# A change to a kernel

A Trainium2 kernel in Tile for eight cores. Each change is traced through the code before it is run; then its result is given, and at the end why.

## The inputs

From the reference program:

~~~python
kernel_name = 'mk_seq_preln_d1_jaxref_r8_30e4da'
_drawn_inputs = setup_float32
def setup_float32(seed: int=0):
    np.random.seed(seed)
    _w = jnp.asarray
    def _L0_attn_setup():
        import math
        import jax, jax.numpy as jnp
        import numpy as np
        N_EMBD = 128
        N_HEAD = 16
        HEAD_DIM = N_EMBD // N_HEAD
        key = jax.random.key(0)
        k1, k2, k3, k4, k5 = jax.random.split(key, 5)
        B, T, C = (1, 512, N_EMBD)
        s = 1.0 / math.sqrt(C)
        return {'x': jax.random.normal(k1, (B, T, C), dtype=jnp.float32), 'w_qkv': jax.random.normal(k2, (C, 3 * C), dtype=jnp.float32) * s, 'b_qkv': jnp.zeros((3 * C,), dtype=jnp.float32), 'w_proj': jax.random.normal(k3, (C, C), dtype=jnp.float32) * s, 'b_proj': jnp.zeros((C,), dtype=jnp.float32)}
    _L0_attn_in = _L0_attn_setup()
    def _L0_ffn_setup():
        import jax, jax.numpy as jnp
        import numpy as np
        B, S, D, H, E = (4, 256, 128, 512, 8)
        THRESHOLD = 0.5
        key = jax.random.key(0)
        ks = jax.random.split(key, 7)
        s_in = 1.0 / np.sqrt(D)
        s_h = 1.0 / np.sqrt(H)
        return {'x': jax.random.normal(ks[0], (B, S, D), dtype=jnp.float32), 'Wg': jax.random.uniform(ks[1], (D, E), jnp.float32, -s_in, s_in), 'bg': jax.random.uniform(ks[2], (E,), jnp.float32, -s_in, s_in), 'W1': jax.random.uniform(ks[3], (E, D, H), jnp.float32, -s_in, s_in), 'b1': jax.random.uniform(ks[4], (E, H), jnp.float32, -s_in, s_in), 'W2': jax.random.uniform(ks[5], (E, H, D), jnp.float32, -s_h, s_h), 'b2': jax.random.uniform(ks[6], (E, D), jnp.float32, -s_h, s_h)}
    _L0_ffn_in = _L0_ffn_setup()
    _d = {'L0_attn_x': _L0_attn_in['x'], 'L0_attn_w_qkv': _L0_attn_in['w_qkv'], 'L0_attn_b_qkv': _L0_attn_in['b_qkv'], 'L0_attn_w_proj': _L0_attn_in['w_proj'], 'L0_attn_b_proj': _L0_attn_in['b_proj'], 'L0_ffn_Wg': _L0_ffn_in['Wg'], 'L0_ffn_bg': _L0_ffn_in['bg'], 'L0_ffn_W1': _L0_ffn_in['W1'], 'L0_ffn_b1': _L0_ffn_in['b1'], 'L0_ffn_W2': _L0_ffn_in['W2'], 'L0_ffn_b2': _L0_ffn_in['b2']}
    _x0 = _d['L0_attn_x']
    _d['L0_attn_x'] = jax.random.normal(jax.random.fold_in(jax.random.key(0), 1), (8, 512, 128), dtype=_x0.dtype)
    del _x0
    return _d
def setup_float32(seed=0):
    import zlib
    import numpy as np
    out = dict(_drawn_inputs(seed))
    spreads = {'L0_attn_b_qkv': (0.0, 0.1), 'L0_attn_b_proj': (0.0, 0.1)}
    factors = {}
    for name, (base, spread) in spreads.items():
        noise = np.random.default_rng([zlib.crc32(name.encode()), seed]).standard_normal(out[name].shape)
        drawn = base * np.exp(spread * noise) if base else spread * noise
        out[name] = jnp.asarray(drawn.astype(out[name].dtype))
    for name, factor in factors.items():
        out[name] = (out[name] * factor).astype(out[name].dtype)
    return out
def setup_inputs():
    return {k: jnp.asarray(v).astype(jnp.bfloat16) for k, v in setup_float32(0).items()}
~~~

## The kernel

This version passes the check below.

~~~python
import concourse.bass as bass
import concourse.tile as tile
from concourse import mybir
FP32 = mybir.dt.float32
BF16 = mybir.dt.bfloat16
U32 = mybir.dt.uint32
ALU = mybir.AluOpType
ACT = mybir.ActivationFunctionType
ENG = mybir.EngineType
GROUPS = [list(range(8))]
EPS = 1e-5
SCALE = 8.0 ** -0.5
def input_shard_spec():
    return {"L0_attn_x": (("core_a", "core_b", "hbm"), None, None)}
def kernel(tc, ins, outs):
    nc = tc.nc
    out = outs[0][:, :, :]
    x_in = ins["L0_attn_x"][0, :, :]
    w_qkv = ins["L0_attn_w_qkv"]
    b_qkv = ins["L0_attn_b_qkv"][:]
    w_proj = ins["L0_attn_w_proj"]
    b_proj = ins["L0_attn_b_proj"][:]
    Wg, bg = ins["L0_ffn_Wg"][:, :], ins["L0_ffn_bg"][:]
    W1, b1 = ins["L0_ffn_W1"][:, :, :], ins["L0_ffn_b1"][:, :]
    W2, b2 = ins["L0_ffn_W2"][:, :, :], ins["L0_ffn_b2"][:, :]
    with (
        tc.sbuf_pool(name="const", bufs=1) as cp,
        tc.psum_pool(name="ps", bufs=1) as pp,
        tc.manual_schedule(engines={ENG.PE, ENG.Activation, ENG.DVE, ENG.Pool, ENG.SP}),
    ):
        V_, G_, A_, P_ = nc.vector, nc.gpsimd, nc.scalar, nc.tensor
        xs = cp.tile([128, 4, 128], BF16, name="xs")
        wr = cp.tile([128, 384], BF16, name="wr")
        rb = cp.tile([128, 384], BF16, name="rb")
        bpb = cp.tile([128, 128], BF16, name="bpb")
        wproj = cp.tile([128, 128], BF16, name="wproj")
        wg = cp.tile([128, 8], BF16, name="wg")
        wg0 = cp.tile([128, 8], BF16, name="wg0")
        w1r = cp.tile([128, 8, 512], BF16, name="w1r")
        rb1 = cp.tile([128, 8, 512], BF16, name="rb1")
        w2 = cp.tile([128, 8, 4, 128], BF16, name="w2")
        b2s = cp.tile([8, 128], BF16, name="b2s")
        zt = cp.tile([8, 512], BF16, name="zt")
        mhalf = cp.tile([128, 4], FP32, name="mhalf")
        dummy = cp.tile([128, 1], FP32, name="dummy")
        ident = cp.tile([128, 128], BF16, name="ident")
        wq = cp.tile([128, 4, 4, 32], BF16, name="wq")
        wk = cp.tile([128, 4, 4, 32], BF16, name="wk")
        wv = cp.tile([128, 16, 9], BF16, name="wv")
        w1 = cp.tile([128, 8, 512], BF16, name="w1")
        xn = cp.tile([128, 4, 128], BF16, name="xn")
        xb = cp.tile([128, 4, 128], FP32, name="xb")
        xnT = [cp.tile([128, 128], BF16, name=f"xnT{b}") for b in range(4)]
        qT = [cp.tile([128, 4, 128], BF16, name=f"qT{b}") for b in range(4)]
        kT = [cp.tile([128, 4, 128], BF16, name=f"kT{b}") for b in range(4)]
        V = [cp.tile([128, 16, 9], BF16, name=f"V{b}") for b in range(4)]
        PT = {(qb, kb): cp.tile([128, 4, 4, 128], BF16, name=f"P{qb}{kb}") for qb in range(4) for kb in range(qb + 1)}
        at = [cp.tile([128, 16, 8], BF16, name=f"at{b}") for b in range(4)]
        x1s = [cp.tile([128, 128], FP32, name=f"x1s{b}") for b in range(4)]
        xn2 = [cp.tile([128, 128], BF16, name=f"xn2{b}") for b in range(4)]
        xT = [cp.tile([128, 128], BF16, name=f"xT{b}") for b in range(4)]
        wt = [cp.tile([128, 8], BF16, name=f"wt{b}") for b in range(4)]
        wT = [cp.tile([8, 128], BF16, name=f"wT{b}") for b in range(4)]
        wB = [cp.tile([128, 8, 128], BF16, name=f"wB{b}") for b in range(4)]
        mine = cp.tile([128, 4, 128], BF16, name="mine")
        xv = x_in.rearrange("(b p) c -> p b c", p=128)
        W1v = W1.rearrange("e d h -> d e h")
        W2v = W2.rearrange("e (p c) d -> p e c d", c=4)
        sy = nc.sync
        sy.dma_start(out=xs[:, 0:1], in_=xv[:, 0:1])
        A_.dma_start(out=wr[1:128], in_=w_qkv[1:128, :])
        sy.dma_start(out=rb[1:128], in_=w_qkv[0:1, :].to_broadcast([127, 384]))
        A_.dma_start(out=wr[0:1], in_=b_qkv.unsqueeze(0))
        sy.dma_start(out=xs[:, 1:4], in_=xv[:, 1:4])
        sy.dma_start(out=bpb[:], in_=b_proj.unsqueeze(0).to_broadcast([128, 128]))
        sy.dma_start(out=wproj[:], in_=w_proj[:, :])
        sy.dma_start(out=w1r[0:1], in_=b1.unsqueeze(0))
        sy.dma_start(out=w1r[1:128, 0:4], in_=W1v[1:128, 0:4])
        sy.dma_start(out=rb1[1:128, 0:4], in_=W1v[0:1, 0:4].to_broadcast([127, 4, 512]))
        sy.dma_start(out=wg[1:128], in_=Wg[1:128, :])
        sy.dma_start(out=wg[0:1], in_=bg.unsqueeze(0))
        sy.dma_start(out=wg0[:], in_=Wg[0:1, :].to_broadcast([128, 8]))
        V_.memset(zt[:].bitcast(U32), 0)
        sy.dma_start(out=rb1[0:1], in_=zt[:])
        sy.dma_start(out=w2[:, 0:4], in_=W2v[:, 0:4])
        sy.dma_start(out=w1r[1:128, 4:8], in_=W1v[1:128, 4:8])
        sy.dma_start(out=rb1[1:128, 4:8], in_=W1v[0:1, 4:8].to_broadcast([127, 4, 512]))
        sy.dma_start(out=b2s[:], in_=b2[:, :])
        sy.dma_start(out=w2[:, 4:8], in_=W2v[:, 4:8])
        V_.memset(wq[:].bitcast(U32), 0)
        V_.memset(wk[:].bitcast(U32), 0)
        V_.memset(wv[:], 0.0)
        V_.memset(wv[0:1, :, 8:9], 1.0)
        V_.memset(rb[0:1].bitcast(U32), 0)
        G_.memset(mhalf[:], -0.5)
        A_.activation(out=dummy[:], in_=mhalf[:, 0:1], func=ACT.Exp)
        G_.memset(ident[:], 0.0)
        G_.affine_select(out=ident[:], in_=ident[:], compare_op=ALU.not_equal, fill=1.0,
                         base=0, pattern=[[-1, 128]], channel_multiplier=1)
        G_.memset(xn[:, :, 0:1], 1.0)
        class Sched:
            LAT = {"PE": {"PE": 0.0, "ACT": 0.19, "DVE": 0.19, "Pool": 0.2},
                   "ACT": {"PE": 0.17, "ACT": 0.13, "DVE": 0.16, "Pool": 0.18},
                   "DVE": {"PE": 0.17, "ACT": 0.17, "DVE": 0.13, "Pool": 0.17},
                   "Pool": {"PE": 0.17, "ACT": 0.17, "DVE": 0.1, "Pool": 0.1}}
            def __init__(self):
                self.ops = {}
                self.banks = {"S": 1, "h": 2, "y": 1, "m": 1}
            def add(self, name, eng, dur, deps, fn, take=None, give=None, at=0.0, prio=0.0, mode=0):
                assert name not in self.ops, name
                self.ops[name] = dict(name=name, eng=eng, dur=dur, deps=deps, fn=fn, take=take, give=give, at=at, prio=prio, mode=mode)
            def run(self, free):
                ops = self.ops
                rank = {}
                users = {n: [] for n in ops}
                for n, o in ops.items():
                    for d in o["deps"]:
                        users[d].append(n)
                def height(n):
                    if n not in rank:
                        o = ops[n]
                        rank[n] = o["dur"] + max([self.LAT[o["eng"]][ops[u]["eng"]] + height(u) for u in users[n]], default=0.0)
                    return rank[n]
                for n in ops:
                    height(n)
                end, order, left = {}, [], dict(ops)
                slots = {t: [0.0] * k for t, k in self.banks.items()}
                held = {}
                mode = 0
                while left:
                    best = None
                    for n, o in left.items():
                        if any(d not in end for d in o["deps"]):
                            continue
                        if o["take"] and not slots[o["take"][0]]:
                            continue
                        t = max([free[o["eng"]], o["at"]] + [end[d] + self.LAT[ops[d]["eng"]][o["eng"]] for d in o["deps"]])
                        if o["take"]:
                            t = max(t, min(slots[o["take"][0]]))
                        if o["eng"] == "PE" and o["mode"] != mode:
                            t += 0.1
                        key = (round(t, 3), -(rank[n] + o["prio"]), n)
                        if best is None or key < best[0]:
                            best = (key, n, t)
                    assert best, ("stuck", list(left))
                    _, n, t = best
                    o = left.pop(n)
                    e = t + o["dur"]
                    end[n] = e
                    free[o["eng"]] = e
                    if o["eng"] == "PE":
                        mode = o["mode"]
                    if o["take"]:
                        tag, key = o["take"]
                        slots[tag].remove(min(slots[tag]))
                        held[tag, key] = True
                    if o["give"]:
                        held.pop(o["give"])
                        slots[o["give"][0]].append(e + 0.17)
                    order.append((t, n))
                self.order, self.end = order, end
                return [ops[n]["fn"] for _, n in sorted(order, key=lambda z: z[0])]
        s = Sched()
        add = s.add
        T = {}
        def tile_ps(key, shape, dt, tag, bufs=1):
            T[key] = pp.tile(shape, dt, name=key[0], tag=tag, bufs=bufs)
            return T[key]
        def tile_sb(key, shape, dt):
            T[key] = cp.tile(shape, dt, name="_".join(map(str, key)))
            return T[key]
        COL = 0.066
        COLD = 0.107
        st = cp.tile([128, 4, 6], FP32, name="st")
        mv = cp.tile([128, 4, 2], FP32, name="mv")
        rs1 = cp.tile([128, 4], FP32, name="rs1")
        def wview(t, lo):
            return t[:, lo:lo + 128].rearrange("p (g i d) -> p g i d", g=4, i=4)
        def vview(t):
            return t[:, 256:384].rearrange("p (h d) -> p h d", d=8)
        WARR, X0, X1 = 3.6, 2.2, 4.0
        add("wq", "DVE", 0.135, [], lambda: V_.tensor_tensor(out=wq[:, :, :, 0:8], in0=wview(wr, 0), in1=wview(rb, 0), op=ALU.subtract), at=WARR, prio=50)
        add("wk", "DVE", 0.135, [], lambda: V_.tensor_tensor(out=wk[:, :, :, 0:8], in0=wview(wr, 128), in1=wview(rb, 128), op=ALU.subtract), at=WARR, prio=49)
        add("wv", "DVE", 0.135, [], lambda: V_.tensor_tensor(out=wv[:, :, 0:8], in0=vview(wr), in1=vview(rb), op=ALU.subtract), at=WARR)
        add("xb", "Pool", 1.1, [], lambda: G_.tensor_tensor(out=xb[:], in0=xs[:], in1=bpb[:].unsqueeze(1).to_broadcast([128, 4, 128]), op=ALU.add), at=8.0)
        def rstd(rs, var):
            G_.tensor_scalar(out=rs, in0=var, scalar1=EPS, scalar2=None, op0=ALU.add)
            G_.tensor_tensor(out=rs, in0=rs, in1=mhalf[:, 0:rs.shape[-1]], op=ALU.pow)
        def ln1(bs, at):
            def stats(b):
                return lambda: V_.bn_stats(out=st[:, b], in_=xs[:, b])
            def aggr(b):
                return lambda: V_.bn_aggr(out=mv[:, b], in_=st[:, b])
            for b in bs:
                add(f"bn{b}", "DVE", 0.2, [], stats(b), at=at)
                add(f"ag{b}", "DVE", 0.075, [f"bn{b}"], aggr(b))
            lo, hi = bs[0], bs[-1] + 1
            add(f"rs{lo}", "Pool", 0.8, [f"ag{b}" for b in bs],
                lambda: rstd(rs1[:, lo:hi], mv[:, lo:hi, 1:2].rearrange("p b o -> p (b o)")))
        ln1([0], X0)
        ln1([1, 2, 3], X1)
        def qkv(b):
            c = 0.107
            src = f"rs{min(b, 1)}"
            add(f"nm{b}", "DVE", 0.22, [src], lambda: V_.tensor_scalar(
                out=xn[:, b, 1:128], in0=xs[:, b, 1:128], scalar1=mv[:, b, 0:1], scalar2=rs1[:, b:b + 1], op0=ALU.subtract, op1=ALU.mult))
            add(f"t{b}", "PE", c, [f"nm{b}"], lambda: P_.transpose(tile_ps(("pt", b), [128, 128], BF16, "m")[:], xn[:, b], ident[:]), take=("m", f"t{b}"))
            if b == 0:
                add(f"xt{b}", "ACT", 0.158, [f"t{b}"], lambda: A_.copy(out=xnT[b][:], in_=T["pt", b][:]), give=("m", f"t{b}"))
            else:
                add(f"xt{b}", "DVE", 0.131, [f"t{b}"], lambda: V_.tensor_copy(out=xnT[b][:], in_=T["pt", b][:]), give=("m", f"t{b}"))
            def mm(w, key):
                def go():
                    p = tile_ps((key, b), [128, 4, 128], FP32, "h", 2)
                    for g in range(4):
                        P_.matmul(p[:, g], w[:, g].rearrange("p i r -> p (i r)"), xnT[b][:], start=True, stop=True)
                return go
            add(f"q{b}", "PE", 4 * c, [f"xt{b}", "wq"], mm(wq, "pq"), take=("h", f"q{b}"))
            add(f"k{b}", "PE", 4 * c, [f"xt{b}", "wk"], mm(wk, "pk"), take=("h", f"k{b}"))
            add(f"qe{b}", "DVE", 0.6, [f"q{b}"], lambda: V_.tensor_copy(out=qT[b][:], in_=T["pq", b][:]), give=("h", f"q{b}"))
            if b in (0, 3):
                add(f"ke{b}", "ACT", 0.48, [f"k{b}"], lambda: A_.copy(out=kT[b][:], in_=T["pk", b][:]), give=("h", f"k{b}"))
            else:
                add(f"ke{b}", "DVE", 0.6, [f"k{b}"], lambda: V_.tensor_copy(out=kT[b][:], in_=T["pk", b][:]), give=("h", f"k{b}"))
            add(f"v{b}", "PE", 0.12, [f"xt{b}", "wv"], lambda: P_.matmul(
                tile_ps(("pv", b), [128, 144], FP32, "y")[:], xnT[b][:], wv[:].rearrange("p h d -> p (h d)"), start=True, stop=True), take=("y", f"v{b}"))
            add(f"ve{b}", "DVE", 0.215, [f"v{b}"], lambda: V_.tensor_copy(
                out=V[b][:].rearrange("p h d -> p (h d)"), in_=T["pv", b][:]), give=("y", f"v{b}"))
        for b in range(4):
            qkv(b)
        def attn(qb, kb):
            u = f"{qb}{kb}"
            P = PT[qb, kb]
            def mm():
                S = tile_ps(("S", qb, kb), [128, 4, 4, 128], FP32, "S")
                for g in range(4):
                    for i in range(4):
                        P_.matmul(S[:, i, g], kT[kb][32 * i:32 * i + 32, g], qT[qb][32 * i:32 * i + 32, g], start=True, stop=True)
            def ex(i):
                return lambda: A_.activation(out=P[:, i:i + 2], in_=T["S", qb, kb][:, i:i + 2], func=ACT.Exp, scale=SCALE)
            def mask(i):
                return lambda: G_.affine_select(out=P[:, i:i + 2], in_=P[:, i:i + 2], compare_op=ALU.is_ge, fill=0.0, base=0,
                                                pattern=[[0, 8], [1, 128]], channel_multiplier=-1)
            prev = f"{qb}{kb + 1}" if kb < qb else (f"{qb - 1}0" if qb else None)
            add("s" + u, "PE", 0.35, [f"qe{qb}", f"ke{kb}"] + (["eb" + prev] if prev else []), mm, take=("S", u), mode=1)
            add("ea" + u, "ACT", 0.904, ["s" + u], ex(0))
            add("eb" + u, "ACT", 0.904, ["s" + u, "ea" + u], ex(2), give=("S", u))
            if kb == qb:
                add("ma" + u, "Pool", 1.033, ["ea" + u], mask(0))
                add("mb" + u, "Pool", 1.033, ["eb" + u], mask(2))
        def pvs(qb):
            kbs = list(range(qb, -1, -1))
            parts = [kbs] if qb == 0 else [kbs[:-1], kbs[-1:]]
            def go(part, first, last):
                def f():
                    po = tile_ps(("po", qb), [128, 16, 9], FP32, "m") if first else T["po", qb]
                    for n, kb in enumerate(part):
                        for i in range(4):
                            for g in range(4):
                                h = 4 * g + i
                                P_.matmul(po[:, h], PT[qb, kb][:, i, g], V[kb][:, h], start=(first and n == 0 and i == 0 and g == 0),
                                          stop=(last and kb == 0), skip_group_check=True)
                return f
            for k, part in enumerate(parts):
                deps = [f"ve{kb}" for kb in part] + [f"eb{qb}{kb}" for kb in part]
                if qb in part:
                    deps += [f"ma{qb}{qb}", f"mb{qb}{qb}"]
                if k == 0 and qb:
                    deps.append(f"z{qb - 1}")
                if k == 1:
                    deps.append(f"pv{qb}0")
                add(f"pv{qb}{k}", "PE", 0.43 * len(part), deps, go(part, k == 0, k == len(parts) - 1),
                    take=("m", f"o{qb}") if k == 0 else None)
            add(f"rec{qb}", "DVE", 0.165, [f"pv{qb}{len(parts) - 1}"], lambda: V_.reciprocal(
                tile_sb(("rec", qb), [128, 16, 1], FP32)[:], T["po", qb][:, :, 8:9]))
            add(f"at{qb}", "DVE", 0.2, [f"rec{qb}"], lambda: V_.tensor_tensor(
                out=at[qb][:], in0=T["po", qb][:, :, 0:8], in1=T["rec", qb][:].to_broadcast([128, 16, 8]), op=ALU.mult), give=("m", f"o{qb}"))
        def prologue(qb):
            add(f"ta{qb}", "PE", COL, [f"at{qb}"], lambda: P_.transpose(
                tile_ps(("pa", qb), [128, 128], BF16, "m")[:], at[qb][:].rearrange("p h d -> p (h d)"), ident[:]), take=("m", f"ta{qb}"))
            add(f"ate{qb}", "DVE", 0.131, [f"ta{qb}"], lambda: V_.tensor_copy(
                out=tile_sb(("aT", qb), [128, 128], BF16)[:], in_=T["pa", qb][:]), give=("m", f"ta{qb}"))
            add(f"pj{qb}", "PE", COL, [f"ate{qb}"], lambda: P_.matmul(
                tile_ps(("pj", qb), [128, 128], FP32, "m")[:], T["aT", qb][:], wproj[:], start=True, stop=True), take=("m", f"pj{qb}"))
            add(f"x1{qb}", "DVE", 0.2, [f"pj{qb}", "xb"], lambda: V_.tensor_tensor(
                out=x1s[qb][:], in0=T["pj", qb][:], in1=xb[:, qb], op=ALU.add), give=("m", f"pj{qb}"))
            add(f"bs{qb}", "DVE", 0.2, [f"x1{qb}"], lambda: V_.bn_stats(out=tile_sb(("st2", qb), [128, 6], FP32)[:], in_=x1s[qb][:]))
            add(f"ba{qb}", "DVE", 0.075, [f"bs{qb}"], lambda: V_.bn_aggr(out=tile_sb(("mv2", qb), [128, 2], FP32)[:], in_=T["st2", qb][:]))
            add(f"rs2{qb}", "Pool", 0.78, [f"ba{qb}"], lambda: rstd(tile_sb(("rs2", qb), [128, 1], FP32)[:], T["mv2", qb][:, 1:2]), prio=20)
            add(f"c0{qb}", "Pool", 0.34, [f"rs2{qb}"], lambda: G_.tensor_scalar(
                out=tile_sb(("c0", qb), [128, 1], FP32)[:], in0=x1s[qb][:, 0:1], scalar1=T["mv2", qb][:, 0:1], scalar2=T["rs2", qb][:],
                op0=ALU.subtract, op1=ALU.mult))
            add(f"n2{qb}", "DVE", 0.256, [f"rs2{qb}"], lambda: V_.tensor_scalar(
                out=xn2[qb][:, 1:128], in0=x1s[qb][:, 1:128], scalar1=T["mv2", qb][:, 0:1], scalar2=T["rs2", qb][:], op0=ALU.subtract, op1=ALU.mult))
            add(f"tb{qb}", "PE", COL, [f"n2{qb}"], lambda: P_.transpose(
                tile_ps(("px", qb), [128, 128], BF16, "m")[:], xn2[qb][:], ident[:]), take=("m", f"tb{qb}"))
            add(f"xT{qb}", "DVE", 0.131, [f"tb{qb}"], lambda: V_.tensor_copy(out=xT[qb][:], in_=T["px", qb][:]), give=("m", f"tb{qb}"))
            add(f"pg{qb}", "PE", 0.02, [f"xT{qb}"], lambda: P_.matmul(
                tile_ps(("pg", qb), [128, 8], FP32, "m")[:], xT[qb][:], wg[:], start=True, stop=True), take=("m", f"pg{qb}"))
            add(f"z{qb}", "DVE", 0.138, [f"pg{qb}", f"c0{qb}"], lambda: V_.scalar_tensor_tensor(
                out=tile_sb(("z", qb), [128, 8], FP32)[:], in0=wg0[:], scalar=T["c0", qb][:], in1=T["pg", qb][:], op0=ALU.mult, op1=ALU.add),
                give=("m", f"pg{qb}"))
            add(f"th{qb}", "ACT", 0.1, [f"z{qb}"], lambda: A_.activation(
                out=tile_sb(("th", qb), [128, 8], FP32)[:], in_=T["z", qb][:], func=ACT.Tanh, scale=0.5), prio=20)
            add(f"pr{qb}", "DVE", 0.07, [f"th{qb}"], lambda: V_.tensor_scalar(
                out=tile_sb(("pr", qb), [128, 8], FP32)[:], in0=T["th", qb][:], scalar1=0.5, scalar2=0.5, op0=ALU.mult, op1=ALU.add))
            add(f"wt{qb}", "DVE", 0.08, [f"pr{qb}"], lambda: V_.scalar_tensor_tensor(
                out=wt[qb][:], in0=T["pr", qb][:], scalar=0.5, in1=T["pr", qb][:], op0=ALU.is_gt, op1=ALU.mult))
            for half in range(2):
                def bc(half=half):
                    p = tile_ps(("pw", qb, half), [128, 4, 128], FP32, "h", 2)
                    for j in range(4):
                        e = 4 * half + j
                        P_.matmul(p[:, j], wt[qb][:, e:e + 1].to_broadcast([128, 128]), ident[:], start=True, stop=True)
                add(f"wb{qb}{half}", "PE", 4 * COL, [f"wt{qb}"], bc, take=("h", f"wb{qb}{half}"))
                eng = "ACT" if half == 0 else "DVE"
                def ev(half=half, eng=eng):
                    o = wB[qb][:, 4 * half:4 * half + 4]
                    if eng == "ACT":
                        A_.copy(out=o, in_=T["pw", qb, half][:])
                    else:
                        V_.tensor_copy(out=o, in_=T["pw", qb, half][:])
                add(f"wbe{qb}{half}", eng, 0.48 if eng == "ACT" else 0.6, [f"wb{qb}{half}"], ev, give=("h", f"wb{qb}{half}"), prio=10 - half)
            add(f"tw{qb}", "PE", COL, [f"wt{qb}"], lambda: P_.transpose(
                tile_ps(("pwt", qb), [8, 128], BF16, "y")[:], wt[qb][:], ident[:]), take=("y", f"tw{qb}"))
            add(f"wT{qb}", "DVE", 0.131, [f"tw{qb}"], lambda: V_.tensor_copy(out=wT[qb][:], in_=T["pwt", qb][:]), give=("y", f"tw{qb}"))
        def prep_w1(e, eng, at):
            E = {"DVE": V_, "Pool": G_}[eng]
            add(f"w1{e}", eng, 0.335 if eng == "DVE" else 1.1, [], lambda: E.tensor_tensor(
                out=w1[:, e], in0=w1r[:, e], in1=rb1[:, e], op=ALU.subtract), at=at, prio=-100 if eng == "Pool" else -3)
        for e in range(8):
            prep_w1(e, "Pool" if e % 2 else "DVE", 9.0 if e < 4 else 13.5)
        def ffn(qb):
            on_act = ON_ACT[qb]
            add(f"yi{qb}", "PE", COL, [f"wT{qb}"], lambda: P_.matmul(
                tile_ps(("y", qb), [128, 128], FP32, "y")[:], wT[qb][:], b2s[:], start=True, stop=False, skip_group_check=True), take=("y", f"y{qb}"))
            for e in range(8):
                u = f"{qb}{e}"
                half = e // 4
                act = e in on_act
                if act:
                    add("xw" + u, "Pool", 0.38, [f"xT{qb}", f"wbe{qb}{half}"], lambda e=e: G_.tensor_tensor(
                        out=tile_sb(("xw", qb, e), [128, 128], BF16)[:], in0=xT[qb][:], in1=wB[qb][:, e], op=ALU.mult))
                def h(e=e, act=act):
                    hp = tile_ps(("hp", qb, e), [128, 4, 128], FP32, "h", 2)
                    src = T["xw", qb, e] if act else xT[qb]
                    for c in range(4):
                        P_.matmul(hp[:, c], w1[:, e].rearrange("p (j c) -> p c j", c=4)[:, c], src[:], start=True, stop=True)
                add("h" + u, "PE", 4 * COL, ["xw" + u if act else f"wbe{qb}{half}", f"w1{e}"], h, take=("h", u))
                def r(e=e, act=act):
                    hT = tile_sb(("hT", qb, e), [128, 4, 128], BF16)
                    if act:
                        A_.activation(out=hT[:], in_=T["hp", qb, e][:], func=ACT.Relu)
                    else:
                        V_.scalar_tensor_tensor(out=hT[:], in0=T["hp", qb, e][:], scalar=0.0,
                                                in1=wB[qb][:, e:e + 1].to_broadcast([128, 4, 128]), op0=ALU.max, op1=ALU.mult)
                add("r" + u, "ACT" if act else "DVE", 0.48 if act else 0.6, ["h" + u] + ([] if act else [f"wbe{qb}{half}"]), r, give=("h", u))
                def y(e=e):
                    for c in range(4):
                        P_.matmul(T["y", qb][:], T["hT", qb, e][:, c], w2[:, e, c], start=False, stop=(e == 7 and c == 3), skip_group_check=True)
                add("y" + u, "PE", 4 * COL, ["r" + u] + ([f"y{qb}{e - 1}"] if e else [f"yi{qb}"]), y)
            add(f"out{qb}", "DVE", 0.2, [f"y{qb}7"], lambda: V_.tensor_tensor(
                out=mine[:, qb], in0=T["y", qb][:], in1=x1s[qb][:], op=ALU.add), give=("y", f"y{qb}"))
        ON_ACT = [(3, 6), (0, 3, 6), (0, 2, 4, 6), (0, 2, 4, 6)]
        for qb in range(4):
            for kb in range(qb, -1, -1):
                attn(qb, kb)
            pvs(qb)
            prologue(qb)
            ffn(qb)
        for b in range(4):
            G_.memset(xn2[b][:, 0:1], 1.0)
        program = s.run({"PE": 0.0, "ACT": 3.6, "DVE": 2.0, "Pool": 2.6})
        for fn in program:
            fn()
        every = cp.tile([128, 8, 512], BF16, name="every")
        with tc.collective(replica_groups=GROUPS, shared_outs=[every[:]], sems=1) as cc:
            (recv,) = cc.sems
            inc = cc.remote_dma_broadcast_einops(every[:], mine[:].rearrange("p b c -> p (b c)"), remote_sem=recv,
                                                 repeat="R p f -> S p R f")
            cc.wait_inc(recv, inc, acquire=[every[:]])
        ov = out.rearrange("r (b p) c -> p r b c", p=128)
        for r in range(8):
            nc.sync.dma_start(out=ov[:, r], in_=every[:, r].rearrange("p (b c) -> p b c", b=4))
~~~

## The check

Each version is built for the chip and then run in the instruction-level simulator with its race detector on. The run must end, and the outputs must be finite and agree with the reference within bounds. A version can fail by a data race, a semaphore race, a deadlock, NaN or inf, wrong values, a read of memory that it has not written, or a refusal by the build. The simulator fills memory that was never written with NaN and refuses most reads of bytes that still belong to an earlier tile. Tile gives a tile its slot at its first write; tiles of one tag take their slots in the order in which the code first writes them, while other ready work may be reordered; a deadlock over slots is found when the kernel is built.

## Change 1, to the kernel above

~~~diff
--- before.py
+++ after.py
@@ -98,6 +98,9 @@
         G_.affine_select(out=ident[:], in_=ident[:], compare_op=ALU.not_equal, fill=1.0,
                          base=0, pattern=[[-1, 128]], channel_multiplier=1)
         G_.memset(xn[:, :, 0:1], 1.0)
+        tri = cp.tile([128, 128], BF16, name="tri")
+        G_.memset(tri[:], 1.0)
+        G_.affine_select(out=tri[:], in_=tri[:], compare_op=ALU.is_ge, fill=0.0, base=0, pattern=[[1, 128]], channel_multiplier=-1)
         class Sched:
             LAT = {"PE": {"PE": 0.0, "ACT": 0.19, "DVE": 0.19, "Pool": 0.2},
                    "ACT": {"PE": 0.17, "ACT": 0.13, "DVE": 0.16, "Pool": 0.18},
@@ -106,9 +109,9 @@
             def __init__(self):
                 self.ops = {}
                 self.banks = {"S": 1, "h": 2, "y": 1, "m": 1}
-            def add(self, name, eng, dur, deps, fn, take=None, give=None, at=0.0, prio=0.0, mode=0):
+            def add(self, name, eng, dur, deps, fn, take=None, give=None, at=0.0, prio=0.0, mode=0, rank=None, soft=()):
                 assert name not in self.ops, name
-                self.ops[name] = dict(name=name, eng=eng, dur=dur, deps=deps, fn=fn, take=take, give=give, at=at, prio=prio, mode=mode)
+                self.ops[name] = dict(name=name, eng=eng, dur=dur, deps=deps, fn=fn, take=take, give=give, at=at, prio=prio, mode=mode, rank=rank, soft=soft)
             def run(self, free):
                 ops = self.ops
                 rank = {}
@@ -123,28 +126,31 @@
                     return rank[n]
                 for n in ops:
                     height(n)
+                for n, o in ops.items():
+                    if o["rank"] is not None:
+                        rank[n] = o["rank"]
                 end, order, left = {}, [], dict(ops)
                 slots = {t: [0.0] * k for t, k in self.banks.items()}
                 held = {}
                 mode = 0
                 while left:
-                    best = None
+                    cand = []
                     for n, o in left.items():
-                        if any(d not in end for d in o["deps"]):
+                        if any(d not in end for d in o["deps"]) or any(d not in end for d in o["soft"]):
                             continue
                         if o["take"] and not slots[o["take"][0]]:
                             continue
                         t = max([free[o["eng"]], o["at"]] + [end[d] + self.LAT[ops[d]["eng"]][o["eng"]] for d in o["deps"]])
                         if o["take"]:
                             t = max(t, min(slots[o["take"][0]]))
-                        if o["eng"] == "PE" and o["mode"] != mode:
-                            t += 0.1
-                        key = (round(t, 3), -(rank[n] + o["prio"]), n)
-                        if best is None or key < best[0]:
-                            best = (key, n, t)
-                    assert best, ("stuck", list(left))
-                    _, n, t = best
+                        cand.append((t, -(rank[n] + o["prio"]), n))
+                    assert cand, ("stuck", list(left))
+                    t0, _, n0 = min(cand)
+                    eng = ops[n0]["eng"]
+                    _, _, n, t = min((r, t, n, t) for t, r, n in cand if ops[n]["eng"] == eng and t <= t0 + SLACK[eng])
                     o = left.pop(n)
+                    if eng == "PE" and o["mode"] != mode:
+                        t += 0.1
                     e = t + o["dur"]
                     end[n] = e
                     free[o["eng"]] = e
@@ -160,6 +166,9 @@
                     order.append((t, n))
                 self.order, self.end = order, end
                 return [ops[n]["fn"] for _, n in sorted(order, key=lambda z: z[0])]
+        PRM = dict(FR0=27.69, FR1=8.02, RR=15.98, YR=37.78, SPE=0.05, SACT=0.23, SDVE=0.22, SPOOL=0.78, PB=[4.7, 3.5, -11.4, -6.7], WB=[8.8, 5.6, 12.8, 12.4], ON=[(2, 5, 6), (0, 4, 5, 6, 7), (0, 1, 2, 3, 4, 5, 6, 7), (0, 1, 4, 5, 6, 7)], W1P=-4.5, W1E='DDDDPDPD', KE='AAAA', WBE='ADADDDAA', XB=4.5)
+        FR0, FR1, RR, YR = PRM["FR0"], PRM["FR1"], PRM["RR"], PRM["YR"]
+        SLACK = {"PE": PRM["SPE"], "ACT": PRM["SACT"], "DVE": PRM["SDVE"], "Pool": PRM["SPOOL"]}
         s = Sched()
         add = s.add
         T = {}
@@ -182,7 +191,7 @@
         add("wq", "DVE", 0.135, [], lambda: V_.tensor_tensor(out=wq[:, :, :, 0:8], in0=wview(wr, 0), in1=wview(rb, 0), op=ALU.subtract), at=WARR, prio=50)
         add("wk", "DVE", 0.135, [], lambda: V_.tensor_tensor(out=wk[:, :, :, 0:8], in0=wview(wr, 128), in1=wview(rb, 128), op=ALU.subtract), at=WARR, prio=49)
         add("wv", "DVE", 0.135, [], lambda: V_.tensor_tensor(out=wv[:, :, 0:8], in0=vview(wr), in1=vview(rb), op=ALU.subtract), at=WARR)
-        add("xb", "Pool", 1.1, [], lambda: G_.tensor_tensor(out=xb[:], in0=xs[:], in1=bpb[:].unsqueeze(1).to_broadcast([128, 4, 128]), op=ALU.add), at=8.0)
+        add("xb", "Pool", 1.1, [], lambda: G_.tensor_tensor(out=xb[:], in0=xs[:], in1=bpb[:].unsqueeze(1).to_broadcast([128, 4, 128]), op=ALU.add), at=PRM["XB"])
         def rstd(rs, var):
             G_.tensor_scalar(out=rs, in0=var, scalar1=EPS, scalar2=None, op0=ALU.add)
             G_.tensor_tensor(out=rs, in0=rs, in1=mhalf[:, 0:rs.shape[-1]], op=ALU.pow)
@@ -218,7 +227,7 @@
             add(f"q{b}", "PE", 4 * c, [f"xt{b}", "wq"], mm(wq, "pq"), take=("h", f"q{b}"))
             add(f"k{b}", "PE", 4 * c, [f"xt{b}", "wk"], mm(wk, "pk"), take=("h", f"k{b}"))
             add(f"qe{b}", "DVE", 0.6, [f"q{b}"], lambda: V_.tensor_copy(out=qT[b][:], in_=T["pq", b][:]), give=("h", f"q{b}"))
-            if b in (0, 3):
+            if PRM["KE"][b] == "A":
                 add(f"ke{b}", "ACT", 0.48, [f"k{b}"], lambda: A_.copy(out=kT[b][:], in_=T["pk", b][:]), give=("h", f"k{b}"))
             else:
                 add(f"ke{b}", "DVE", 0.6, [f"k{b}"], lambda: V_.tensor_copy(out=kT[b][:], in_=T["pk", b][:]), give=("h", f"k{b}"))
@@ -243,14 +252,19 @@
                                                 pattern=[[0, 8], [1, 128]], channel_multiplier=-1)
             prev = f"{qb}{kb + 1}" if kb < qb else (f"{qb - 1}0" if qb else None)
             add("s" + u, "PE", 0.35, [f"qe{qb}", f"ke{kb}"] + (["eb" + prev] if prev else []), mm, take=("S", u), mode=1)
-            add("ea" + u, "ACT", 0.904, ["s" + u], ex(0))
-            add("eb" + u, "ACT", 0.904, ["s" + u, "ea" + u], ex(2), give=("S", u))
+            add("ea" + u, "ACT", 0.904, ["s" + u], ex(0), prio=1)
+            add("eb" + u, "ACT", 0.904, ["s" + u], ex(2), give=("S", u), soft=["ea" + u])
             if kb == qb:
                 add("ma" + u, "Pool", 1.033, ["ea" + u], mask(0))
-                add("mb" + u, "Pool", 1.033, ["eb" + u], mask(2))
+                if qb == 0:
+                    add("mb" + u, "DVE", 0.6, ["eb" + u], lambda: V_.tensor_tensor(
+                        out=P[:, 2:4].rearrange("p i g t -> p (i g) t"), in0=P[:, 2:4].rearrange("p i g t -> p (i g) t"),
+                        in1=tri[:].unsqueeze(1).to_broadcast([128, 8, 128]), op=ALU.mult), prio=5)
+                else:
+                    add("mb" + u, "Pool", 1.033, ["eb" + u], mask(2))
         def pvs(qb):
             kbs = list(range(qb, -1, -1))
-            parts = [kbs] if qb == 0 else [kbs[:-1], kbs[-1:]]
+            parts = [[kb] for kb in kbs]
             def go(part, first, last):
                 def f():
                     po = tile_ps(("po", qb), [128, 16, 9], FP32, "m") if first else T["po", qb]
@@ -267,8 +281,8 @@
                     deps += [f"ma{qb}{qb}", f"mb{qb}{qb}"]
                 if k == 0 and qb:
                     deps.append(f"z{qb - 1}")
-                if k == 1:
-                    deps.append(f"pv{qb}0")
+                if k:
+                    deps.append(f"pv{qb}{k - 1}")
                 add(f"pv{qb}{k}", "PE", 0.43 * len(part), deps, go(part, k == 0, k == len(parts) - 1),
                     take=("m", f"o{qb}") if k == 0 else None)
             add(f"rec{qb}", "DVE", 0.165, [f"pv{qb}{len(parts) - 1}"], lambda: V_.reciprocal(
@@ -276,6 +290,9 @@
             add(f"at{qb}", "DVE", 0.2, [f"rec{qb}"], lambda: V_.tensor_tensor(
                 out=at[qb][:], in0=T["po", qb][:, :, 0:8], in1=T["rec", qb][:].to_broadcast([128, 16, 8]), op=ALU.mult), give=("m", f"o{qb}"))
         def prologue(qb):
+            def add(name, *a, **k):
+                k["prio"] = k.get("prio", 0) + PRM["WB" if name[:2] in ("wb", "pr", "wt", "th", "tw", "wT") else "PB"][qb]
+                s.add(name, *a, **k)
             add(f"ta{qb}", "PE", COL, [f"at{qb}"], lambda: P_.transpose(
                 tile_ps(("pa", qb), [128, 128], BF16, "m")[:], at[qb][:].rearrange("p h d -> p (h d)"), ident[:]), take=("m", f"ta{qb}"))
             add(f"ate{qb}", "DVE", 0.131, [f"ta{qb}"], lambda: V_.tensor_copy(
@@ -313,7 +330,7 @@
                         e = 4 * half + j
                         P_.matmul(p[:, j], wt[qb][:, e:e + 1].to_broadcast([128, 128]), ident[:], start=True, stop=True)
                 add(f"wb{qb}{half}", "PE", 4 * COL, [f"wt{qb}"], bc, take=("h", f"wb{qb}{half}"))
-                eng = "ACT" if half == 0 else "DVE"
+                eng = "ACT" if PRM["WBE"][2 * qb + half] == "A" else "DVE"
                 def ev(half=half, eng=eng):
                     o = wB[qb][:, 4 * half:4 * half + 4]
                     if eng == "ACT":
@@ -327,26 +344,27 @@
         def prep_w1(e, eng, at):
             E = {"DVE": V_, "Pool": G_}[eng]
             add(f"w1{e}", eng, 0.335 if eng == "DVE" else 1.1, [], lambda: E.tensor_tensor(
-                out=w1[:, e], in0=w1r[:, e], in1=rb1[:, e], op=ALU.subtract), at=at, prio=-100 if eng == "Pool" else -3)
+                out=w1[:, e], in0=w1r[:, e], in1=rb1[:, e], op=ALU.subtract), at=at, prio=PRM["W1P"])
         for e in range(8):
-            prep_w1(e, "Pool" if e % 2 else "DVE", 9.0 if e < 4 else 13.5)
+            prep_w1(e, "DVE" if PRM["W1E"][e] == "D" else "Pool", 9.0 if e < 4 else 13.5)
         def ffn(qb):
             on_act = ON_ACT[qb]
             add(f"yi{qb}", "PE", COL, [f"wT{qb}"], lambda: P_.matmul(
-                tile_ps(("y", qb), [128, 128], FP32, "y")[:], wT[qb][:], b2s[:], start=True, stop=False, skip_group_check=True), take=("y", f"y{qb}"))
+                tile_ps(("y", qb), [128, 128], FP32, "y")[:], wT[qb][:], b2s[:], start=True, stop=False, skip_group_check=True), take=("y", f"y{qb}"), rank=FR0 - FR1 * 8 * qb)
             for e in range(8):
                 u = f"{qb}{e}"
                 half = e // 4
+                hr = FR0 - FR1 * (8 * qb + e)
                 act = e in on_act
                 if act:
                     add("xw" + u, "Pool", 0.38, [f"xT{qb}", f"wbe{qb}{half}"], lambda e=e: G_.tensor_tensor(
-                        out=tile_sb(("xw", qb, e), [128, 128], BF16)[:], in0=xT[qb][:], in1=wB[qb][:, e], op=ALU.mult))
+                        out=tile_sb(("xw", qb, e), [128, 128], BF16)[:], in0=xT[qb][:], in1=wB[qb][:, e], op=ALU.mult), rank=hr + 1)
                 def h(e=e, act=act):
                     hp = tile_ps(("hp", qb, e), [128, 4, 128], FP32, "h", 2)
                     src = T["xw", qb, e] if act else xT[qb]
                     for c in range(4):
                         P_.matmul(hp[:, c], w1[:, e].rearrange("p (j c) -> p c j", c=4)[:, c], src[:], start=True, stop=True)
-                add("h" + u, "PE", 4 * COL, ["xw" + u if act else f"wbe{qb}{half}", f"w1{e}"], h, take=("h", u))
+                add("h" + u, "PE", 4 * COL, ["xw" + u if act else f"wbe{qb}{half}", f"w1{e}"], h, take=("h", u), rank=hr)
                 def r(e=e, act=act):
                     hT = tile_sb(("hT", qb, e), [128, 4, 128], BF16)
                     if act:
@@ -354,14 +372,14 @@
                     else:
                         V_.scalar_tensor_tensor(out=hT[:], in0=T["hp", qb, e][:], scalar=0.0,
                                                 in1=wB[qb][:, e:e + 1].to_broadcast([128, 4, 128]), op0=ALU.max, op1=ALU.mult)
-                add("r" + u, "ACT" if act else "DVE", 0.48 if act else 0.6, ["h" + u] + ([] if act else [f"wbe{qb}{half}"]), r, give=("h", u))
+                add("r" + u, "ACT" if act else "DVE", 0.48 if act else 0.6, ["h" + u] + ([] if act else [f"wbe{qb}{half}"]), r, give=("h", u), rank=hr + RR)
                 def y(e=e):
                     for c in range(4):
                         P_.matmul(T["y", qb][:], T["hT", qb, e][:, c], w2[:, e, c], start=False, stop=(e == 7 and c == 3), skip_group_check=True)
-                add("y" + u, "PE", 4 * COL, ["r" + u] + ([f"y{qb}{e - 1}"] if e else [f"yi{qb}"]), y)
+                add("y" + u, "PE", 4 * COL, ["r" + u] + ([f"y{qb}{e - 1}"] if e else [f"yi{qb}"]), y, rank=hr - YR)
             add(f"out{qb}", "DVE", 0.2, [f"y{qb}7"], lambda: V_.tensor_tensor(
-                out=mine[:, qb], in0=T["y", qb][:], in1=x1s[qb][:], op=ALU.add), give=("y", f"y{qb}"))
-        ON_ACT = [(3, 6), (0, 3, 6), (0, 2, 4, 6), (0, 2, 4, 6)]
+                out=mine[:, qb], in0=T["y", qb][:], in1=x1s[qb][:], op=ALU.add), give=("y", f"y{qb}"), rank=100)
+        ON_ACT = PRM["ON"]
         for qb in range(4):
             for kb in range(qb, -1, -1):
                 attn(qb, kb)
~~~

### Trace

1. Hunks in order.
   - `tri` is a new [128,128] BF16 tile, written by two Pool instructions before the scheduler class.
   - `add` gains `rank` and `soft`. `run` overrides ranks, picks with a per-engine `SLACK`, and adds the PE mode cost after the pick.
   - `PRM` holds new constants: `XB`, `KE` (all K evacuations on ACT), `WBE`, `W1E`, `W1P`, `ON`.
   - `eb` drops its hard dependency on `ea` and gets `soft`. `mb00` moves from Pool to DVE and multiplies by `tri`.
   - `pvs` splits into one part per `kb`, still in tag "m".
   - The prologue gets a local `add` that shifts priorities. The ffn ops get explicit ranks, and more experts go through `xw` on Pool.

2. `tri`: is it complete before use, and is it the same mask? `G_.memset(tri[:], 1.0)` writes all 128x128 elements. The select keeps t - p >= 0 and otherwise fills 0. The old mask used `pattern=[[0, 8], [1, 128]], channel_multiplier=-1`, also t - p >= 0. P has keys on partitions and queries on the last axis, so the triangle is identical. Both writes are emitted before any op of `program`, so the DVE read comes after them and Tile orders it.

3. `mb00` operands: `P[:, 2:4]` is [128,2,4,128], merged to [128,8,128]. The merge of i and g is contiguous. `tri[:].unsqueeze(1).to_broadcast([128, 8, 128])` has the same shape. All operands are BF16 in SBUF from partition 0, so DVE may take two SBUF inputs in one quadrant. Output and in0 are exactly the same pattern in an elementwise op, with no shifted overlap. Could Exp give inf, so that inf times 0 is NaN? Inputs are layer-normed, weights are scaled by 1/sqrt(128) and the head dim is 8, so q and k entries are of order 1 and scores times 8^-0.5 are a few units. Exp stays far from overflow.

4. Names and closures. `SLACK` is a local of `kernel`, assigned before `s.run`, and visible to the method as a closure. The pick unpacks `for t, r, n in cand` and takes the min of `(r, t, n, t)`, so `n` and `t` belong to one candidate. In `add`, parameter `rank` is stored in the dict, while `run` has its own `rank` dict. The prologue's `add` is defined as its first statement and calls `s.add`; existing `prio=20` and `prio=10 - half` arrive as keywords and are summed. `KE` has 4 letters, `WBE` and `W1E` 8, `PB`, `WB` and `ON` 4 entries. Every index stays in range.

5. Does the new pick break emission order? For a chosen op, t >= end[d] + LAT for each dependency, and durations are positive, so t exceeds the producer's t. The mode cost is added before `order.append((t, n))` and before `end`, so it propagates. On one engine `free` rises monotonically. A delay within `SLACK` idles the engine but never places a consumer before its producer in the sort.

6. `soft`: can `eb` be emitted before `ea`? The test `any(d not in end for d in o["soft"])` bars `eb` until `ea` is scheduled. Both are ACT, and `free["ACT"]` is then at least `ea`'s end. So `eb` still follows `ea`, and its `give=("S", u)` still follows both readers of the four S banks. The next `s` op carries `"eb" + prev` as a hard dependency.

7. Slots: S uses 4 banks, h 2, y 1, m 1, eight in all, unchanged. A take starts at or after a release's e + 0.17, so the last reader is emitted before the next first write in that slot. The gives are the last readers: `at` after `rec`, `r` for h, `out` for y, `z` for pg.

8. Could "m" be held by an op that needs "m" again? Take qb=1: `pv10` takes m after `z0`, `eb11`, `ve1` and both masks. `pv11` needs `ve0` and `eb10`; `eb10` needs `qe1` (already needed by `s11`) and `ke0`. No further transpose in m is required. For qb=3, the middle parts `pv31` and `pv32` need `eb32`, `eb31` and earlier V tiles, which `z2` already implies; the last, `pv33`, needs `eb30`. None takes m. For qb=0 there is one part. Every holder completes.

9. Could "y" or "h" stick? `y{qb}` holds y until `out`. Meanwhile `h`, `r`, `xw` and `wbe` of that qb need only h slots. A non-ACT `h` waits for its `wbe` before taking h, and an ACT one waits through `xw`, so no h holder waits on a later h taker. `tw` and `v3` just wait for `out`. The `stuck` assertion is not reached, and the emitted list is a valid sequential order, so in-order queues do not form a cycle.

10. Accumulation in the split parts. For qb=3 the parts are [3],[2],[1],[0]. `first` holds only at k=0, where n=0, i=0, g=0 sets start on `po[:, 0]`. The Trainium skill's PSUM page says that start clears written bits over the whole bank for the written quadrants; the other 15 heads then overwrite on first touch and add later. 144 columns fit one bank. Stop is set at `last and kb == 0`. Can another start hit the bank between parts? Tag m has one slot, held from part 0 to `at`, so interleaved PE work lands in S, h or y. The chain `pv{qb}{k - 1}` keeps parts ordered.

11. Do moved dependencies lose data? Part k waits for `ve{kb}` and `eb{qb}{kb}`. The diagonal part also waits for `ma` and `mb`, and `mb00` keeps its name on DVE. `eb` implies `ea` was emitted, so both halves of P are written in code order before the matmuls.

12. More ACT experts. `ON` for qb=2 lists all eight. Each gets `xw` = xT times wB on Pool, SBUF only, legal there. Gates are zero or above 0.5, so relu(w·h) = w·relu(h), the bias row included. `T["xw", qb, e]` is set before `h` through the dependency. The `xw` tiles grow from 13 to 22, adding 9·256 = 2304 bytes, plus 256 for `tri`. The total is roughly 150 KB per partition against about 208 KB.

13. Engine changes. `ke` and `wbe` copies from PSUM to BF16 SBUF are legal on both ACT and DVE. `w1{e}` on DVE or Pool has SBUF operands only, and `h` still lists `w1{e}`. Earlier `xb` or `w1` places only change when the engine waits for the DMA; the times in `at` are estimates and the data dependency stays with Tile.

14. Weighing: the change reorders a schedule whose dependencies remain complete. The riskiest new access is the split PV accumulation held in the single m bank across other PE work; `take=("m", f"o{qb}") if k == 0` and the chain dependency close it. `mb00` is closed by the full write of `tri`. No fault was found, so the version is expected to pass.

Verdict before the run: it passes the check (chance of passing: 91 in 100).

### Result

The version passed the check.

## Why change 1 passed

A near version deadlocked:

~~~text
concourse.bass_interp.DeadlockException: Deadlock detected!
Tile S_511 (needed by I-512, InstMatmult from kernel.py::247) is waiting for a slot of tag 'S' (without tag= or offset=, a tile's tag is its name) of pool 'ps' (bufs=1); all of that tag's slots are held by S_440.
If the tiles on a line above must be live at the same time, raise bufs= for their tag or give some of them another tag.
Core 0, ins I-513, InstMatmult from kernel.py::247 deadlocked waiting for instruction I-512, InstMatmult from kernel.py::247 to start in instruction I-513
[cut]
~~~

From that version to this one (the hunks that bear on the fault; 2 others are left out):

~~~diff
--- before.py
+++ after.py
@@ -137,5 +137,5 @@
                     cand = []
                     for n, o in left.items():
-                        if any(d not in end for d in o["deps"]):
+                        if any(d not in end for d in o["deps"]) or any(d not in end for d in o["soft"]):
                             continue
                         if o["take"] and not slots[o["take"][0]]:
@@ -167,5 +167,5 @@
                 self.order, self.end = order, end
                 return [ops[n]["fn"] for _, n in sorted(order, key=lambda z: z[0])]
-        PRM = dict(FR0=23.39, FR1=0.98, RR=3.57, YR=58.59, SPE=0.06, SACT=0.84, SDVE=0.14, SPOOL=0.68, PB=[6.8, 6.3, 0.3, -8.6], WB=[11.6, 18.5, 27.8, 11.3], ON=[(0, 6, 7), (0, 1, 2, 3, 4, 5, 6, 7), (0, 1, 3, 4, 5, 6, 7), (0, 1, 3, 4, 5)], W1P=19.11, W1E='PDDPDPPD', KE='AADA', WBE='AAADDDDD', XB=6.3)
+        PRM = dict(FR0=27.69, FR1=8.02, RR=15.98, YR=37.78, SPE=0.05, SACT=0.23, SDVE=0.22, SPOOL=0.78, PB=[4.7, 3.5, -11.4, -6.7], WB=[8.8, 5.6, 12.8, 12.4], ON=[(2, 5, 6), (0, 4, 5, 6, 7), (0, 1, 2, 3, 4, 5, 6, 7), (0, 1, 4, 5, 6, 7)], W1P=-4.5, W1E='DDDDPDPD', KE='AAAA', WBE='ADADDDAA', XB=4.5)
         FR0, FR1, RR, YR = PRM["FR0"], PRM["FR1"], PRM["RR"], PRM["YR"]
         SLACK = {"PE": PRM["SPE"], "ACT": PRM["SACT"], "DVE": PRM["SDVE"], "Pool": PRM["SPOOL"]}
~~~

The riskiest edit is in `attn`: `eb` loses its hard dependency on `ea`, yet `eb` alone carries `give=("S", u)` for the single `S` slot, and of the two exponentials the next score op waits hard only for `"eb" + prev`. Both exponentials read the same `S` tile. If `eb` could be emitted first, the slot would count as free while `ea` was still to come. The next `s` op's matmuls, the first writes of the next `S` tile, could then be emitted ahead of `ea`, a reader of the old tile. PE then waits for `ea`, and an ACT op placed before `ea` that needs a later PE result can close the circle.

`soft=["ea" + u]`, with `any(d not in end for d in o["soft"])`, bars that: `eb` is picked only after `ea`. Both run on ACT and `free[o["eng"]] = e` rises, so `ea` sorts before `eb`, and `eb` before the next `s`.

The near version's `run` lacks that test, so no `soft` entry can act there; its `eb` line is not printed. Without a hard dependency only `prio=1` favours `ea`, and off the diagonal that is too little: no op lists `ea` there, while `eb` gains height from the next `s`, which lists `"eb" + prev`, and from the PV parts. Its message shows the result: `S_511`, needed by a matmul, waits for a slot of tag 'S' whose only slot is held by `S_440`. The constants in `PRM` differ too and may decide whether other ACT work keeps `ea` behind the next `s`; the `soft` edge removes that order for any constants. The message gives the one slot and its holder; the release of a tile depends on every op that accesses it, so on `ea` as well as on `eb`.

On a chip. No chip run of this version is shown, and a pass in the simulator leaves that open.

The trace in hindsight. The forecast was right. Step 6 decided it: it names the `soft` test, the rise of `free["ACT"]` and the `S` slot handed back by `eb`. Step 8 is false in "which `z2` already implies": `z2` stands behind the PV parts of block 2, so it implies `eb22`, `eb21`, `eb20` and the V tiles 0 to 2, but not `eb32` or `eb31`. Those need `s32` and `s31`, which take only S, so the step's end still holds. The pass settles in the simulator the doubts on slots, split accumulation and `tri`. Step 14 ranked the PV split above the `S` order, though the near run broke on `S`.

To carry over. When a hand-written scheduler's hard dependency between two readers of a one-slot PSUM tile is dropped, check that something other than priority still emits the reader that releases the slot last.
